# A change to a kernel

A Trainium2 kernel in raw Bass. Each change is traced through the code before it is run; then its result is given, and at the end why.

## The inputs

From the reference program:

~~~python
kernel_name = 'mk_xattn_ffn_d1_seqx_r8_5c8827'
~~~

The reference program's inputs, by name, type and shape:

~~~text
x: float32 [1, 1024, 128]
ctx_1024: float32 [1, 6404, 128]
L0_xattn_w_cq: float32 [128]
L0_xattn_b_cq: float32 []
L0_xattn_w_c: float32 [128]
L0_xattn_b_c: float32 []
L0_xattn_w_q: float32 [128]
L0_xattn_b_q: float32 []
L0_xattn_W_l: float32 [128, 512]
L0_xattn_b_l: float32 [128]
L0_ffn_wr: float32 [128, 8]
L0_ffn_br: float32 [8]
L0_ffn_w1: float32 [8, 128, 512]
L0_ffn_b1: float32 [8, 512]
L0_ffn_w2: float32 [8, 512, 128]
L0_ffn_b2: float32 [8, 128]
~~~

## The kernel

This version passes the check below. Parts that the changes do not touch are left out, as marked.

~~~python
import concourse.bass as bass
from concourse import mybir
from contextlib import ExitStack
import math
F32 = mybir.dt.float32
F16 = mybir.dt.float16
I32 = mybir.dt.int32
ACT = mybir.ActivationFunctionType
ALU = mybir.AluOpType
AX = mybir.AxisListType
P = 128
def build(nc, x, ctxT, w3, b3, wlT, b_l, wr, br, w1, b1, w2, b2, out):
    N, D = x.shape
    Q = ctxT.shape[1]
    E, _, F = w1.shape
    T = N // P
    QT = -(-Q // P)
    QP = QT * P
    FC = F // P
    CH = 512
    NCH = -(-Q // CH)
    GR = 2 * CH
    NG = -(-Q // GR)
    TW = GR // P
    TAILP = QP - (NG - 1) * GR
    QE = Q - (NG - 1) * GR
    GS = 16.0
    LIFT = 14 * math.log(2.0)
# ... lines 29 to 39 stand in the diff
    RING = 3
    FILLS = -(-NB // RING)
    BATCHES = ((0, 3), (3, 7), (7, 11), (11, NB))
    XRE = E * F + (F + D) + (F + D) // 2
    AHEAD = 5
    SLOTS = 8
    PARTS = 4
    BANKS = 3
# ... lines 48 to 53 left out
    with es:
        def sb(name, shape, dt=F32):
            return es.enter_context(nc.sbuf_tensor(name, shape, dt))
        def sem(name):
            return es.enter_context(nc.semaphore(name))
        tri = sb("tri", [P, E, E])
# ... lines 60 to 62 left out
        wp = sb("wp", [P, 4, E * F], F16)
# ... lines 64 to 67 left out
        S = sb("S", [P, SLOTS, GR])
# ... lines 69 to 78 left out
        ones = sb("ones", [P, P])
# ... lines 80 to 82 left out
        before = sb("before", [P, P], F16)
        ones16 = sb("ones16", [P, P], F16)
        stageT = sb("stageT", [P, Q])
# ... lines 86 to 103 left out
        eb = sb("eb", [P, T])
        es1 = sb("es1", [P, 1])
        warm = sb("warm", [P, 3])
        Bi = sb("Bi", [P, 1])
        q2c = sb("q2c", [P, 1])
# ... lines 109 to 122 stand in the diff
        qT_flat = qT[:, :, :, :].rearrange("p n a w -> p (n a w)")
        aT, caT = qT_flat[:, 0:2 * N].bitcast(F32), qT_flat[:, 2 * N:4 * N].bitcast(F32)
        pay = qT_flat[:, 4 * N:4 * N + 2 * T * ROW].bitcast(F32).rearrange("p (t w) -> p t w", w=ROW)
        at = [0]
        late = S[:, 3:SLOTS, :].rearrange("p s w -> p (s w)")
        def carve(n, dt=F32):
            at[0] += n
# ... lines 130 to 146 stand in the diff
        x2n = pay[:, :, 0:D]
# ... lines 148 to 158 stand in the diff
        psS = [es.enter_context(nc.psum_tensor(f"psS{i}", [P, GR], F32)) for i in range(BANKS)]
        psX = es.enter_context(nc.psum_tensor("psX", [P, CH], F32))
        psO = es.enter_context(nc.psum_tensor("psO", [P, CH], F32))
        psA = [psO, psX]
        x_landed = sem("x_landed")
# ... lines 164 to 211 left out
        x2n_ready = sem("x2n_ready")
# ... lines 213 to 216 left out
        chosen_ready = sem("chosen_ready")
        ranks_in_psum = sem("ranks_in_psum")
        dve_chain = sem("dve_chain")
        route_consts = sem("route_consts")
# ... lines 221 to 226 left out
        tokens_ready = sem("tokens_ready")
        experts_ready = sem("experts_ready")
        pos_ready = sem("pos_ready")
        rows_sent = sem("rows_sent")
        rows_landed = [sem(f"rows_landed{g}") for g in range(len(BATCHES))]
        rest_landed = [sem(f"rest_landed{g}") for g in range(len(BATCHES))]
        block_w_landed = [sem(f"block_w_landed{k}") for k in range(WSLOTS)]
        chosen_rows = sem("chosen_rows")
        xT_in_psum = sem("xT_in_psum")
        xT_high = sem("xT_high")
        xT_low = sem("xT_low")
        h_in_psum = sem("h_in_psum")
        h_high = sem("h_high")
        h_full = sem("h_full")
        h_low = sem("h_low")
        y_in_psum = sem("y_in_psum")
        y_part = sem("y_part")
        y_ready = sem("y_ready")
# ... lines 245 to 261 stand in the diff
        aT_psum = [psS[2][:, 0:CH], psS[2][:, CH:GR], psS[2][:, CH:GR], psO[:, 0:P]]
        z_psum = [psS[0][:, 0:CH], psS[1][:, 0:CH], psO[:, P:P + D]]
        x2T_psum = [psS[2][:, 0:CH], psS[2][:, CH:GR]]
# ... lines 265 to 271 stand in the diff
            w = cols(n, GR)[1] - n * GR
            buf = qT[:, n, :, :] if n < NG - 1 else qTend[:, :, :]
            return buf[:, 0, 0:w], buf[:, 1, 0:w]
        def rows_of(n):
            k = len(tiles(n))
# ... lines 277 to 296 left out
        def block_w(b):
            k = b % WSLOTS
            return spare[k // (WSLOTS // 2)][:, k % (WSLOTS // 2) * 4 * F:(k % (WSLOTS // 2) + 1) * 4 * F]\
                .rearrange("p (a f) -> p a f", f=F)
        @block.sync
        def _(sp):
            sp.dma_start(x_sb[:, :, :], x.rearrange("(t p) d -> p t d", p=P)).then_inc(x_landed, 16)
            for n in range(NG):
                a, b = cols(n, GR)
                sp.dma_start(stageT[:, a:b], ctxT[:, a:b]).then_inc(qT_landed[n], 16)
            sp.dma_start(blr[:, :], b_l.rearrange("(o d) -> o d", o=1).broadcast_to([P, D])).then_inc(late_landed, 16)
            sp.dma_start(brs[:, :], br.rearrange("(o d) -> o d", o=1).broadcast_to([P, E])).then_inc(late_landed, 16)
            sp.dma_start(wrs[:, :], wr).then_inc(late_landed, 16)
            sp.dma_start(wl[:, :, :], wlT.rearrange("(k p) o -> p k o", p=P)).then_inc(late_landed, 16)
            for n in (0, 2, 1, 3, 5, 4, 6):
                sp.wait_ge(qTh_ready, n + 1)
                if n in DVE_LOW:
                    sp.wait_ge(qTl_ready, DVE_LOW.index(n) + 1)
                else:
                    sp.wait_ge(qTl_pool_ready, POOL_LOW.index(n) + 1)
                src, dst = rows_of(n)
                sp.dma_start_transpose(dst, src).then_inc(qn_landed[n], 16)
            def transpose(t, e):
                wait_low(sp, t, e)
                if t > 0:
                    sp.wait_ge(pv_done, (t - 1) * NG + e + 1)
                src, _, _, dst = piece(t, e)
                sp.dma_start_transpose(dst, src).then_inc(pT_landed[e], 16)
# ... lines 325 to 328 left out
            def load_w2(k):
                n = E // H
                sp.dma_start(stageT[:, k * WC:(k + 1) * WC].rearrange("p (e k d) -> p e k d", k=FC, d=D),
                             w2[k * n:(k + 1) * n].rearrange("e (k p) d -> p e k d", p=P)).then_inc(w_landed[H + k], 16)
# ... lines 333 to 335 left out
            for r in (0, 32):
                sp.dma_start(b12f[r:r + E, 0:F], b1).then_inc(b12_landed, 16)
                sp.dma_start(b12f[r:r + E, F:F + D], b2).then_inc(b12_landed, 16)
            for e in range(1, NG):
                transpose(0, e)
            sp.dma_start(x_re, x.rearrange("(t p) d -> p t d", p=P)).then_inc(x_re_landed, 16)
# ... lines 342 to 350 left out
            sp.wait_ge(empty_ready, 2)
            for k in range(FILLS):
                k0, k1 = k * RING, min((k + 1) * RING, NB)
                sp.dma_start(xs[k0 * P:k1 * P, :].rearrange("(k p) w -> p k w", p=P),
                             empty[:, :].unsqueeze(1).broadcast_to([P, k1 - k0, ROW])).then_inc(slots_emptied, 16)
            expert_reg = [sp.alloc_register(f"expert{j}") for j in range(NB)]
            sp.wait_ge(w_low, T)
            sp.wait_ge(experts_ready, 1)
            sp.reg_load(expert_reg[0:FIRST], bexp[0:1, 0:FIRST])
# ... lines 360 to 366 stand in the diff
                sp.dma_start(rows[:, s0:s1, a:b],
# ... lines 368 to 397 stand in the diff
            nc.gpsimd.memset(ones[:, :], 1.0).then_inc(consts_ready, 1)
            pool.wait_ge(consts_ready, 2)
            nc.gpsimd.affine_select(out=idf[:, :], in_=idf[:, :], compare_op=ALU.not_equal, fill=1.0, base=0,
                                    pattern=[[-1, P]], channel_multiplier=1).then_inc(consts_ready, 1)
            nc.gpsimd.memset(qTend[:, :, :], 0.0).then_inc(consts_ready, 1)
            nc.gpsimd.memset(Ptail[:, :, :], 0.0).then_inc(consts_ready, 1)
            for n in POOL_LOW:
                pool.wait_ge(qTh_ready, n + 1)
                hi, lo = columns(n)
                for a in range(0, GR, CHUNK):
                    r = slice(a, a + CHUNK)
                    last = nc.gpsimd.tensor_tensor(lo[:, r], stageT[:, n * GR + a:n * GR + a + CHUNK], hi[:, r],
                                                   ALU.subtract)
# ... lines 411 to 414 left out
            def then(ins):
                step[0] += 1
                ins.then_inc(route_consts, 1)
                pool.wait_ge(route_consts, step[0])
            def numbers(dst, n, pattern, base=0):
# ... lines 420 to 426 stand in the diff
                                         pattern=[[1, E], [-1, E]], channel_multiplier=0))
            then(nc.gpsimd.memset(ones16[:, :], 1.0))
            then(nc.gpsimd.affine_select(out=before[:, :], in_=ones16[:, :], compare_op=ALU.is_gt, fill=0.0, base=0,
                                         pattern=[[1, P]], channel_multiplier=-1))
            then(nc.gpsimd.iota(token[:, :], pattern=[[P, T]], base=0, channel_multiplier=1))
            then(nc.gpsimd.tensor_copy(row_no[:, :], token[:, 0:1]))
            then(nc.gpsimd.tensor_scalar(row_no[32:64, :], row_no[32:64, :], -32.0, None, ALU.add))
            def low_piece(t, e):
                pool.wait_ge(high_done, t * NG + e + 1)
                _, hi, lo, _ = piece(t, e)
# ... lines 437 to 442 left out
            nc.gpsimd.tensor_scalar(g32[:, CH:N], cT[:, CH:N], vecs16[:, 0:1], vecs16[:, 1:2], ALU.mult,
                                    ALU.add).then_inc(late_g_ready, 1)
            pool.wait_ge(late_g_ready, 1)
            nc.gpsimd.tensor_copy(gh[:, CH:N], g32[:, CH:N]).then_inc(late_gh_ready, 1)
            pool.wait_ge(late_gh_ready, 1)
            nc.gpsimd.tensor_tensor(gl[:, CH:N], g32[:, CH:N], gh[:, CH:N], ALU.subtract).then_inc(late_gl_ready, 1)
            low_piece(0, 3)
            pool.wait_ge(b12_landed, 64)
            then(nc.gpsimd.memset(b12[:, :], 0.0))
            then(nc.gpsimd.tensor_copy(b12[0:E, :], b12f[0:E, :]))
            then(nc.gpsimd.tensor_copy(b12t[32:32 + E, :], b12f[32:32 + E, :]))
            nc.gpsimd.tensor_tensor(b12[32:32 + E, :], b12f[32:32 + E, :], b12t[32:32 + E, :],
                                    ALU.subtract).then_inc(b12_ready, 1)
            pool.wait_ge(b12_ready, 1)
            nc.gpsimd.memset(empty[:, :], 0.0).then_inc(empty_ready, 1)
# ... lines 458 to 467 stand in the diff
                pool.wait_ge(w_landed[n], 16)
                if n == H:
                    pool.wait_ge(w_low, H)
                for a in range(0, WC, CHUNK):
                    last = nc.gpsimd.tensor_copy(parts[:, 0, at + a:at + a + CHUNK], src[:, a:a + CHUNK])
                last.then_inc(w_high, 1)
                pool.wait_ge(w_high, n + 1)
                for a in range(0, WC, CHUNK):
                    last = nc.gpsimd.tensor_tensor(parts[:, 1, at + a:at + a + CHUNK], src[:, a:a + CHUNK],
                                                   parts[:, 0, at + a:at + a + CHUNK], ALU.subtract)
# ... lines 478 to 481 left out
            nc.gpsimd.tensor_tensor(x_re, x_re, blr[:, :].unsqueeze(1).broadcast_to([P, T, D]),
                                    ALU.add).then_inc(x_re_ready, 1)
# ... lines 484 to 486 left out
                low_piece(t, 3)
                for n in splits[t]:
                    split(n)
            for e in (1, 3, 5):
# ... lines 491 to 506 stand in the diff
                                        oob_is_err=False).then_inc(y_landed, 16)
            pool.wait_ge(y_landed, 16 * NB)
        @block.scalar
        def _(act):
# ... lines 511 to 516 left out
            nc.scalar.activation(warm[:, 0:1], ones[:, 0:1], ACT.Sqrt)
            deviation(1, 0, H)
            for n in range(NG):
# ... lines 520 to 523 left out
                nc.scalar.copy(columns(n)[0], stageT[:, a:b]).then_inc(qTh_ready, 1)
            act.wait_ge(cT_in_psum, 1)
            act.wait_ge(g_ready, 2)
            nc.scalar.copy(cT[:, 0:CH], cT_psum[0][:, :]).then_inc(cT_ready, 1)
# ... lines 528 to 533 left out
            nc.scalar.copy(cT[:, CH:N], cT_psum[1][:, :]).then_inc(cT_ready, 1)
# ... lines 535 to 539 left out
            def high(t, e):
# ... lines 541 to 548 left out
                _, hi, _, _ = piece(t, e)
                nc.scalar.copy(hi, slot(t, e)).then_inc(high_done, 1)
# ... lines 551 to 562 left out
            for t in range(H, TA):
                nc.scalar.activation(x2n[:, t, :], x1[:, t, :], ACT.Identity, bias=sc1[:, t:t + 1],
                                     scale=rstd[:, t:t + 1]).then_inc(x2n_act_ready, 1)
            for g, (a, b) in enumerate(((0, H), (H, TA))):
                act.wait_ge(x2T_in_psum, g + 1)
                nc.scalar.copy(x2T[:, a * P:b * P], x2T_psum[g][:, 0:(b - a) * P]).then_inc(x2T_ready, 1)
# ... lines 569 to 576 stand in the diff
                act.wait_ge(xT_in_psum, g + 1)
                nc.scalar.copy(xTp[:, 0, s0:s1, :], psXT[g % 2][:, 0:(s1 - s0) * P].rearrange("p (b w) -> p b w", w=P))\
                    .then_inc(xT_high, 1)
            def hidden(b):
                i = b % RING
                act.wait_ge(h_in_psum, b + 1)
                if b >= RING:
                    act.wait_ge(y_in_psum, b - RING + 1)
# ... lines 585 to 591 stand in the diff
                hidden(b)
        @block.vector
        def _(dve):
            chain = [0]
            def link(ins):
                chain[0] += 1
                ins.then_inc(dve_chain, 1)
                dve.wait_ge(dve_chain, chain[0])
# ... lines 600 to 607 left out
            def variance(t0, t1):
                r = slice(t0, t1)
                nc.vector.tensor_scalar(sc2[:, r], mv[:, r, 1], EPS, None, ALU.add).then_inc(var_ready, 1)
# ... lines 611 to 619 left out
            def normalise(src, dst, t0, t1, done):
                variance(t0, t1)
                deviation(t0, t1)
                for t in range(t0, t1):
                    nc.vector.tensor_scalar(dst[:, t, :], src[:, t, :], mv[:, t, 0:1], rstd[:, t:t + 1],
                                            ALU.subtract, ALU.mult).then_inc(done, 1)
# ... lines 626 to 629 left out
            nc.vector.tensor_scalar(vecs16[:, :], vecs[:, 0:2], GS, None, ALU.mult).then_inc(vecs16_ready, 1)
            dve.wait_ge(vecs16_ready, 1)
            nc.vector.tensor_copy(b3r[:, :], b3s[:, :].broadcast_to([3, T])).then_inc(g_ready, 1)
# ... lines 633 to 636 left out
            nc.vector.tensor_tensor(gl[:, 0:CH], g32[:, 0:CH], gh[:, 0:CH], ALU.subtract).then_inc(g_ready, 1)
            def low_qT(n):
# ... lines 639 to 641 left out
                nc.vector.tensor_tensor(lo, stageT[:, a:b], hi, ALU.subtract).then_inc(qTl_ready, 1)
            def scores(u, n):
                dve.wait_ge(scores_in_psum, u * NG + n + 1)
                past = u * (NG - 1) + n - SLOTS
                if past == -1:
                    dve.wait_ge(c_late_ready, T - H)
# ... lines 648 to 657 left out
            def row_max(u):
                dve.wait_ge(scores_out, (u + 1) * NG)
                nc.vector.tensor_reduce(out=mx[:, u:u + 1], in_=mxp[:, :], axis=AX.X, op=ALU.max).then_inc(max_parts, 1)
                dve.wait_ge(max_parts, u + 1)
                nc.vector.tensor_scalar(negb[:, u:u + 1], mx[:, u:u + 1], -1.0, LIFT,
                                        ALU.mult, ALU.add).then_inc(negb_ready, 1)
            def low(t, e):
# ... lines 665 to 667 left out
                _, hi, lo, _ = piece(t, e)
                nc.vector.tensor_tensor(lo, slot(t, e), hi, ALU.subtract).then_inc(low_done, 1)
            def attended(t):
                acc = psA[t % 2]
                nc.vector.tensor_reduce(out=Ls[:, :], in_=Lp[:, t * NG:(t + 1) * NG], axis=AX.X,
                                        op=ALU.add).then_inc(o_small, 1)
# ... lines 674 to 677 left out
                nc.vector.tensor_scalar(otmp[:, :], acc[:, 0:D], Li[:, :], None, ALU.mult).then_inc(o_small, 1)
                dve.wait_ge(o_small, 3 * t + 3)
                nc.vector.scalar_tensor_tensor(out=a_sb[:, t * D:(t + 1) * D], in0=acc[:, D:2 * D],
                                               scalar=Li[:, :], in1=otmp[:, :], op0=ALU.mult,
                                               op1=ALU.add).then_inc(o_out, 1)
# ... lines 683 to 690 left out
            nc.vector.scalar_tensor_tensor(out=sc1[:, H:T], in0=mv[:, H:T, 0], scalar=-1.0, in1=rstd[:, H:T],
                                           op0=ALU.mult, op1=ALU.mult).then_inc(shift_ready, 1)
# ... lines 693 to 698 left out
            for u in range(1, T):
# ... lines 700 to 708 left out
                if u == 1:
                    dve.wait_ge(row_term_in_psum, 1)
                    nc.vector.tensor_copy(row_term[:, :], psX[:, 0:T]).then_inc(row_term_ready, 1)
            low(T - 2, NG - 1)
            def transposed(g):
# ... lines 714 to 718 left out
                nc.vector.tensor_tensor(caT[:, a:b], aT[:, a:b], cT[:, a:b], ALU.mult).then_inc(caT_ready, 1)
# ... lines 720 to 730 left out
            nc.vector.tensor_reduce(out=m1[:, :], in_=Mrow[:, :], axis=AX.X, op=ALU.max).then_inc(m1_ready, 1)
# ... lines 732 to 734 left out
            nc.vector.tensor_reduce(out=m2[:, :], in_=psS[1][0:1, 0:P], axis=AX.X, op=ALU.max).then_inc(m2_ready, 1)
            transposed(0)
            dve.wait_ge(top_in_psum, 1)
            nc.vector.tensor_scalar(nM[:, :], psS[0][:, CH:CH + 1], -1.0, None, ALU.mult).then_inc(nM_ready, 1)
# ... lines 739 to 745 left out
            nc.vector.scalar_tensor_tensor(out=wc2[:, :], in0=wl[:, 3, :], scalar=q2c[:, :], in1=wl[:, 0, :],
                                           op0=ALU.mult, op1=ALU.add).then_inc(wc2_ready, 1)
# ... lines 748 to 756 left out
            nc.vector.scalar_tensor_tensor(out=sc1[:, H:TA], in0=mv[:, H:TA, 0], scalar=-1.0, in1=rstd[:, H:TA],
                                           op0=ALU.mult, op1=ALU.mult).then_inc(shift_ready, 1)
            for t in range(H):
                nc.vector.tensor_scalar(x2n[:, t, :], x1[:, t, :], mv[:, t, 0:1], rstd[:, t:t + 1],
                                        ALU.subtract, ALU.mult).then_inc(x2n_ready, 1)
            attended(T - 1)
            transposed(3)
            iob = iota_e[:, :].unsqueeze(1)
            def best(logits, t0, t1):
                n, r = t1 - t0, slice(t0, t1)
                io = iob.broadcast_to([P, n, E])
                logit = logits.rearrange("p (t e) -> p t e", e=E)
                link(nc.vector.tensor_reduce(out=rmx[:, r], in_=logit, axis=AX.X, op=ALU.max))
                link(nc.vector.tensor_tensor(cand[:, r, :], logit,
                                             rmx[:, r].unsqueeze(2).broadcast_to([P, n, E]), ALU.is_lt))
                link(nc.vector.scalar_tensor_tensor(out=cand[:, r, :], in0=cand[:, r, :], scalar=float(E), in1=io,
                                                    op0=ALU.mult, op1=ALU.add))
                link(nc.vector.tensor_reduce(out=rmx[:, r], in_=cand[:, r, :], axis=AX.X, op=ALU.min))
                return io, rmx[:, r].unsqueeze(2).broadcast_to([P, n, E])
# ... lines 776 to 786 stand in the diff
                                         nblk[:, :].unsqueeze(1).broadcast_to([P, E, E]), ALU.mult))
# ... lines 788 to 808 stand in the diff
                nc.vector.tensor_tensor(xTp[:, 1, s0:s1, :],
                                        psXT[g % 2][:, 0:(s1 - s0) * P].rearrange("p (b w) -> p b w", w=P),
                                        xTp[:, 0, s0:s1, :], ALU.subtract).then_inc(xT_low, 1)
            def hidden_low(b):
                i = b % RING
                dve.wait_ge(h_full, b + 1)
                nc.vector.tensor_tensor(hp[:, i, 1, :], hf[:, i, :], hp[:, i, 0, :], ALU.subtract).then_inc(h_low, 1)
# ... lines 816 to 841 stand in the diff
                if b >= 1:
                    finish_half(b - 1)
# ... lines 844 to 855 stand in the diff
            def turn_c(h):
                for t in range(h * H, (h + 1) * H):
                    if h == 0:
                        pe.wait_ge(c_ready, t + 1)
                    else:
                        pe.wait_ge(c_late_ready, t - H + 1)
                    last = nc.tensor.transpose(cT_psum[h][:, (t - h * H) * P:(t - h * H + 1) * P], c_sb[:, t, :],
# ... lines 863 to 865 left out
            def scores(u, c):
# ... lines 867 to 870 left out
                dst = bank(u, n)[:, (c % 2) * CH:(c % 2) * CH + b - a]
# ... lines 872 to 904 left out
            for c in range(NCH):
                if c % 2 == 0 and c // 2 in DVE_LOW:
                    pe.wait_ge(qTl_ready, DVE_LOW.index(c // 2) + 1)
                elif c % 2 == 0:
                    pe.wait_ge(qTl_pool_ready, POOL_LOW.index(c // 2) + 1)
# ... lines 910 to 933 left out
            def linear_a(g):
# ... lines 935 to 939 left out
                for t in range(t0, t1):
                    k = t // H if t < T - 1 else 2
                    dst = z_psum[k][:, (t - GROUPS[k][0]) * D:(t - GROUPS[k][0] + 1) * D]
                    r = slice(t * P, (t + 1) * P)
                    nc.tensor.matmul(dst, aT[:, r], wl[:, 1, :], start=(t == GROUPS[k][0]), stop=False,
                                     skip_group_check=True)
# ... lines 946 to 953 left out
            def turn_x2():
                for g, (t0, t1) in enumerate(((0, H), (H, TA))):
                    if g == 0:
                        pe.wait_ge(x2n_ready, H)
                    else:
                        pe.wait_ge(x2n_act_ready, TA - H)
# ... lines 960 to 963 left out
            def router():
                pe.wait_ge(late_landed, 16 * NLATE)
                nc.tensor.matmul(router_psum.rearrange("p (t e) -> p t e", e=E), ones[0:1, :],
                                 brs[0:1, :].unsqueeze(1).broadcast_to([1, TA, E]), start=True, stop=False,
                                 skip_group_check=True)
# ... lines 969 to 985 left out
            nc.tensor.transpose(psS[1][0:1, 0:P], m1[:, :], idf[:, :]).then_inc(m1T_in_psum, 1)
# ... lines 987 to 1004 left out
                weighted(T - 1, e)
            turn_x2()
            turn_a(3)
            router()
# ... lines 1009 to 1015 stand in the diff
                                 oneh[:, t, :].unsqueeze(1).broadcast_to([P, TA - 1 - t, E]),
                                 start=False, stop=(t == TA - 2), skip_group_check=True)
# ... lines 1018 to 1061 stand in the diff
            def down(b):
                i = b % RING
                if b >= RING:
                    pe.wait_ge(y_ready, b - RING + 1)
                pe.wait_ge(h_high, b + 1)
                for f in range(FC):
                    nc.tensor.matmul(psY[i].rearrange("p (a d) -> p a d", a=2), hp[:, i, 0, f * P:(f + 1) * P],
                                     weights(b)[:, 2:4, f * P:(f + 1) * P],
                                     start=(f == 0), stop=False, skip_group_check=True)
                nc.tensor.matmul(psY[i][:, 0:D], bias_rows(b), b12[:, F:F + D], start=False, stop=False, skip_group_check=True)
                pe.wait_ge(h_low, b + 1)
                for f in range(FC):
                    last = nc.tensor.matmul(psY[i][:, 0:D], hp[:, i, 1, f * P:(f + 1) * P],
                                            weights(b)[:, 2, f * P:(f + 1) * P],
                                            start=False, stop=(f == FC - 1), skip_group_check=True)
                last.then_inc(y_in_psum, 1)
# ... lines 1078 to 1096 stand in the diff
    import concourse.bacc as _bacc
    from concourse import mybir as _mybir
    from concourse.bass_utils import run_bass_kernel_spmd as _run
    a = {k: _np.asarray(v) for k, v in inputs.items()}
    arrays = {
        "in_x": a["x"][0],
        "in_ctxT": a["ctx_1024"][0].T,
        "in_w3": _np.stack([a["L0_xattn_w_cq"], a["L0_xattn_w_q"], a["L0_xattn_w_c"]], axis=1),
# ... lines 1105 to 1122 left out
~~~

## The check

Each version is built for the chip and then run in the instruction-level simulator with its race detector on. The run must end, and the outputs must be finite and agree with the reference within bounds. A version can fail by a data race, a semaphore race, a deadlock, NaN or inf, wrong values, a read of memory that it has not written, or a refusal by the build. The simulator fills memory that was never written with NaN and refuses most reads of bytes that still belong to an earlier tile.

## Change 1, to the kernel above

~~~diff
--- before.py
+++ after.py
@@ -29,11 +29,10 @@
     EPS = 1e-5
     WC = E * F // (T // 2)
     TA = T - 1
-    NB = TA + E - 1
-    NBLK = E + NB
-    ROUTE_CONSTS = 19
+    NB = T + E - 1
+    ROUTE_CONSTS = 16
     WSLOTS = 12
-    FIRST = 2
+    FIRST = 4
     NSMALL, NLATE = 2, 4
     ROW = 2 * D + 1
     NOWHERE = 1 << 20
@@ -109,14 +108,13 @@
         wrs = sb("wrs", [P, E])
         brs = sb("brs", [P, E])
         iota_e = sb("iota_e", [P, E])
-        kedge = sb("kedge", [P, E, TA])
+        kedge = sb("kedge", [P, E, T])
         slot_no = sb("slot_no", [P, NB, E])
         row_no = sb("row_no", [P, 1])
         token = sb("token", [P, T], I32)
         wc2 = gh[:, 0:2 * D].bitcast(F32)
         x_re = stageT[:, XRE:XRE + N].rearrange("p (t d) -> p t d", d=D)
         b12 = stageT[:, XRE + N:XRE + N + (F + D) // 2].bitcast(F16)
-        pick = stageT[:, E * F:E * F + E * P // 2].bitcast(F16).rearrange("p (e w) -> p e w", w=P)
         empty = stageT[:, E * F + E * P // 2:E * F + E * P // 2 + ROW]
         ints = stageT[:, XRE - NB * E:XRE].bitcast(I32)
         w1raw = w2p[:, :, :].rearrange("p a n -> p (a n)").bitcast(F32)
@@ -130,17 +128,19 @@
             got = late[:, at[0] - n:at[0]]
             return got.bitcast(dt) if dt != F32 else got
         rows = carve(NB * ROW).rearrange("p (b w) -> p b w", w=ROW)
-        more = carve(E * TA).rearrange("p (a b) -> p a b", b=TA)
+        more = carve(E * T).rearrange("p (a b) -> p a b", b=T)
         below = carve(E * E).rearrange("p (a b) -> p a b", b=E)
         rank = carve(TA * E).rearrange("p (a b) -> p a b", b=E)
         cand = carve(T * E).rearrange("p (a b) -> p a b", b=E)
-        mask = carve(E)
-        chosen = carve(NB // 2, F16)
+        chosen = carve((NB + 1) // 2, F16)
         past = carve(NB * E).rearrange("p (a b) -> p a b", b=E)
-        oneh = carve(TA * E // 2, F16).rearrange("p (a b) -> p a b", b=E)
+        hit = carve(NB * E).rearrange("p (a b) -> p a b", b=E)
+        oneh = carve(T * E // 2, F16).rearrange("p (a b) -> p a b", b=E)
         nblk, sblk, eblk = carve(E), carve(E), carve(E)
-        posf, rmx, bexpf = carve(TA), carve(T), carve(NB)
-        pos, bexp = carve(TA, I32), carve(NB, I32)
+        nall, extra, ahead, shift = carve(E), carve(E), carve(E), carve(E)
+        place, over, opened, worth = carve(E), carve(E), carve(E), carve(E)
+        posf, rmx, bexpf, fix = carve(T), carve(T), carve(NB), carve(NB)
+        pos, bexp, bexp_all = carve(T, I32), carve(NB, I32), carve(NB, I32)
         parts_ring = Phl[:, :, :, :].rearrange("p r a w -> p (r a w)")
         spare = [PT[:, :, :].rearrange("p j c -> p (j c)"), qn[:, :, :].rearrange("p j d -> p (j d)")]
         hp = parts_ring[:, 0:RING * 2 * F].rearrange("p (r a f) -> p r a f", r=RING, a=2)
@@ -148,11 +148,10 @@
         x1 = pay[:, :, D:2 * D]
         x2T = S[:, 0, :]
         hf = parts_ring[:, RING * 2 * F:RING * 4 * F].bitcast(F32).rearrange("p (r f) -> p r f", f=F)
-        xTp = S[:, 1:3, :].rearrange("p r w -> p (r w)")[:, 0:(NB + 1) * P].bitcast(F16)\
+        xTp = S[:, 1:3, :].rearrange("p r w -> p (r w)")[:, 0:NB * P].bitcast(F16)\
             .rearrange("p (a b w) -> p a b w", a=2, w=P)
         yf = stageT[:, 0:NB * D].rearrange("p (b d) -> p b d", d=D)
         yt = stageT[:, NB * D:(NB + RING) * D].rearrange("p (r d) -> p r d", d=D)
-        y7 = stageT[:, (NB + RING) * D:(NB + RING + E) * D].rearrange("p (e d) -> p e d", d=D)
         x_sb = S[:, SLOTS - 1, :].rearrange("p (t d) -> p t d", d=D)
         b12f = stageT[0:40, E * F:E * F + F + D]
         b12t = stageT[0:40, E * F + F + D:E * F + F + D + (F + D) // 2].bitcast(F16)
@@ -245,17 +244,17 @@
         y_landed = sem("y_landed")
         x7T_in_psum = sem("x7T_in_psum")
         x7T_ready = sem("x7T_ready")
-        x7T_high = sem("x7T_high")
-        x7T_low = sem("x7T_low")
         router7_in_psum = sem("router7_in_psum")
-        mask_ready = sem("mask_ready")
-        out7_landed = sem("out7_landed")
+        chosen7_ready = sem("chosen7_ready")
+        ranks7_in_psum = sem("ranks7_in_psum")
+        pos7_ready = sem("pos7_ready")
+        last_sent = sem("last_sent")
         xs = nc.dram_tensor("rows_by_expert", [NB * P, ROW], F32).ap()
         block = es.enter_context(nc.Block())
         psH = [psS[i][:, 0:CH] for i in range(RING)]
         psY = [psS[i][:, CH:CH + 2 * D] for i in range(RING)]
         psXT = [psX, psO]
-        X_TURN = [E - 1, E + 1] + [E + s0 - 3 for s0, _ in BATCHES[2:]]
+        X_TURN = [0, 1] + [s0 - 3 for s0, _ in BATCHES[2:]]
         H = T // 2
         GROUPS = ((0, H), (H, T - 1), (T - 1, T))
         TURNS = ((0, H), (H, T - 2), (T - 2, T - 1), (T - 1, T))
@@ -265,7 +264,9 @@
         cT_psum = [psO, psX]
         router_psum = psS[0][:, CH:CH + TA * E]
         rank_psum, count_psum = psS[0][:, 0:TA * E], psS[1][:, 0:E]
-        x7T_psum, router7_psum = psO[:, 2 * P:3 * P], psX[:, 0:E]
+        both7_psum = psX[:, 0:2 * E]
+        rank7_psum, count7_psum = psX[:, 0:E], psX[:, E:2 * E]
+        x7T_psum, router7_psum = psO[:, 2 * P:3 * P], psS[1][:, 2 * E:3 * E]
         POOL_LOW = (0, 2, 3, 5)
         DVE_LOW = [n for n in range(NG) if n not in POOL_LOW]
         def columns(n):
@@ -360,7 +361,7 @@
             ex = [sp.snap(r, min_val=0, max_val=E - 1) for r in expert_reg[0:FIRST]]
             def fetch(b):
                 if b >= WSLOTS:
-                    sp.wait_ge(y_in_psum, E + b - WSLOTS + 1)
+                    sp.wait_ge(y_in_psum, b - WSLOTS + 1)
                 sp.dma_start(block_w(b), wp[:, :, bass.ds(ex[b] * F, F)]).then_inc(block_w_landed[b % WSLOTS], 16)
             def block_rows(g, a, b, done):
                 s0, s1 = BATCHES[g]
@@ -368,30 +369,28 @@
                              xs[s0 * P:s1 * P, a:b].rearrange("(b p) w -> p b w", p=P)).then_inc(done[g], 16)
             for b in range(FIRST):
                 fetch(b)
-            sp.reg_load(expert_reg[FIRST:NB], bexp[0:1, FIRST:NB])
+            sp.wait_ge(experts_ready, 2)
+            sp.reg_load(expert_reg[FIRST:NB], bexp_all[0:1, FIRST:NB])
             ex += [sp.snap(r, min_val=0, max_val=E - 1) for r in expert_reg[FIRST:NB]]
             sp.wait_ge(rows_sent, 16 * TA)
+            sp.wait_ge(last_sent, 16)
             block_rows(0, 0, D, rows_landed)
             block_rows(1, 0, D, rows_landed)
-            fetch(2)
+            fetch(4)
             block_rows(0, D, ROW, rest_landed)
-            fetch(3)
+            fetch(5)
             block_rows(1, D, ROW, rest_landed)
-            fetch(4)
-            fetch(5)
+            fetch(6)
             block_rows(2, 0, D, rows_landed)
-            fetch(6)
+            fetch(7)
             block_rows(2, D, ROW, rest_landed)
-            fetch(7)
             fetch(8)
+            fetch(9)
             block_rows(3, 0, D, rows_landed)
-            fetch(9)
+            fetch(10)
             block_rows(3, D, ROW, rest_landed)
-            for b in range(10, NB):
+            for b in range(11, NB):
                 fetch(b)
-            sp.wait_ge(y_ready, E)
-            sp.dma_start(out[TA * P:N, :], y7[:, E - 1, :]).then_inc(out7_landed, 16)
-            sp.wait_ge(out7_landed, 16)
         @block.gpsimd
         def _(pool):
             nc.gpsimd.memset(idf[:, :], 0.0).then_inc(consts_ready, 1)
@@ -420,7 +419,7 @@
                 then(nc.gpsimd.iota(ints[:, 0:n], pattern=pattern, base=base, channel_multiplier=0))
                 then(nc.gpsimd.tensor_copy(dst, ints[:, 0:n]))
             numbers(iota_e[:, :], E, [[1, E]])
-            numbers(kedge[:, :, :].rearrange("p e k -> p (e k)"), E * TA, [[0, E], [P, TA]])
+            numbers(kedge[:, :, :].rearrange("p e k -> p (e k)"), E * T, [[0, E], [P, T]])
             numbers(slot_no[:, :, :].rearrange("p b e -> p (b e)"), NB * E, [[P, NB], [0, E]])
             then(nc.gpsimd.memset(tri[:, :, :], float(P)))
             then(nc.gpsimd.affine_select(out=tri[:, :, :], in_=tri[:, :, :], compare_op=ALU.is_gt, fill=0.0, base=0,
@@ -458,10 +457,6 @@
             pool.wait_ge(empty_ready, 1)
             nc.gpsimd.iota(empty[:, 2 * D:ROW].bitcast(I32), pattern=[[0, 1]], base=NOWHERE,
                            channel_multiplier=0).then_inc(empty_ready, 1)
-            then(nc.gpsimd.memset(pick[:, :, :], 0.0))
-            for r in (0, 32):
-                then(nc.gpsimd.affine_select(out=pick[:, :, :], in_=pick[:, :, :], compare_op=ALU.not_equal, fill=1.0,
-                                             base=-r, pattern=[[-1, E], [0, P]], channel_multiplier=1))
             def split(n):
                 parts, raw, at = (w1p, w1raw, n * WC) if n < H else (w2p, stageT, (n - H) * WC)
                 src = raw[:, at:at + WC]
@@ -491,16 +486,20 @@
                 low_piece(T - 1, e)
             pool.wait_ge(x2n_ready, H)
             pool.wait_ge(x2n_act_ready, TA - H)
-            nc.gpsimd.tensor_copy(pay[:, 0:TA, 2 * D:ROW].bitcast(I32),
-                                  token[:, 0:TA].unsqueeze(2)).then_inc(tokens_ready, 1)
+            nc.gpsimd.tensor_copy(pay[:, :, 2 * D:ROW].bitcast(I32),
+                                  token[:, :].unsqueeze(2)).then_inc(tokens_ready, 1)
             pool.wait_ge(tokens_ready, 1)
             pool.wait_ge(slots_emptied, 16 * FILLS)
             pool.wait_ge(pos_ready, 1)
             for t in range(TA):
                 pool.indirect_dma_start(out=xs, out_offset=bass.IndirectOffsetOnAxis(ap=pos[:, t:t + 1], axis=0),
                                         in_=pay[:, t, :], in_offset=None).then_inc(rows_sent, 16)
+            pool.wait_ge(x2n_ready, H + 1)
+            pool.wait_ge(pos7_ready, 1)
+            pool.indirect_dma_start(out=xs, out_offset=bass.IndirectOffsetOnAxis(ap=pos[:, TA:T], axis=0),
+                                    in_=pay[:, TA, :], in_offset=None).then_inc(last_sent, 16)
             for b in range(NB):
-                pool.wait_ge(y_ready, E + b + 1)
+                pool.wait_ge(y_ready, b + 1)
                 pool.indirect_dma_start(out=out, out_offset=bass.IndirectOffsetOnAxis(
                                             ap=rows[:, b, 2 * D:ROW].bitcast(I32), axis=0),
                                         in_=yf[:, b, :], in_offset=None, bounds_check=N - 1,
@@ -569,8 +568,6 @@
             deviation(4, TA, T)
             nc.scalar.activation(warm[:, 2:3], es1[:, :], ACT.Gelu)
             act.wait_ge(x7T_in_psum, 1)
-            nc.scalar.copy(xTp[:, 0, NB, :], x7T_psum).then_inc(x7T_high, 1)
-            act.wait_ge(x7T_low, 1)
             nc.scalar.copy(x2T[:, TA * P:N], x7T_psum).then_inc(x7T_ready, 1)
             def x_high(g):
                 s0, s1 = BATCHES[g]
@@ -585,7 +582,7 @@
                     act.wait_ge(h_low, b - RING + 1)
                 nc.scalar.activation(hp[:, i, 0, :], psH[i], ACT.Gelu).then_inc(h_high, 1)
                 nc.scalar.activation(hf[:, i, :], psH[i], ACT.Gelu).then_inc(h_full, 1)
-            for b in range(NBLK):
+            for b in range(NB):
                 for g, (s0, _) in enumerate(BATCHES):
                     if b == X_TURN[g]:
                         x_high(g)
@@ -776,11 +773,11 @@
             dve.wait_ge(route_consts, ROUTE_CONSTS)
             dve.wait_ge(router_in_psum, 1)
             io, first = best(router_psum, 0, TA)
-            nc.vector.tensor_tensor(oneh[:, :, :], io, first, ALU.is_equal).then_inc(chosen_ready, 1)
+            nc.vector.tensor_tensor(oneh[:, 0:TA, :], io, first, ALU.is_equal).then_inc(chosen_ready, 1)
             residual(2)
             statistics(x1, TA, T)
             dve.wait_ge(ranks_in_psum, 1)
-            link(nc.vector.tensor_tensor(more[:, :, :], count_psum.unsqueeze(2).broadcast_to([P, E, TA]),
+            link(nc.vector.tensor_tensor(more[:, :, :], count_psum.unsqueeze(2).broadcast_to([P, E, T]),
                                          kedge[:, :, :], ALU.is_gt))
             link(nc.vector.tensor_reduce(out=nblk[:, :], in_=more[:, :, :], axis=AX.X, op=ALU.add))
             link(nc.vector.tensor_tensor(below[:, :, :], tri[:, :, :],
@@ -788,21 +785,49 @@
             link(nc.vector.tensor_reduce(out=sblk[:, :], in_=below[:, :, :], axis=AX.X, op=ALU.add))
             link(nc.vector.tensor_tensor(rank[:, :, :], rank_psum.rearrange("p (t e) -> p t e", e=E),
                                          sblk[:, :].unsqueeze(1).broadcast_to([P, TA, E]), ALU.add))
-            link(nc.vector.tensor_tensor(rank[:, :, :], rank[:, :, :], oneh[:, :, :], ALU.mult))
-            link(nc.vector.tensor_reduce(out=posf[:, :], in_=rank[:, :, :], axis=AX.X, op=ALU.add))
-            nc.vector.tensor_copy(pos[:, :], posf[:, :]).then_inc(pos_ready, 1)
+            link(nc.vector.tensor_tensor(rank[:, :, :], rank[:, :, :], oneh[:, 0:TA, :], ALU.mult))
+            link(nc.vector.tensor_reduce(out=posf[:, 0:TA], in_=rank[:, :, :], axis=AX.X, op=ALU.add))
+            nc.vector.tensor_copy(pos[:, 0:TA], posf[:, 0:TA]).then_inc(pos_ready, 1)
             normalise(x1, x2n, TA, T, x2n_ready)
             link(nc.vector.scalar_tensor_tensor(out=eblk[:, :], in0=nblk[:, :], scalar=float(P), in1=sblk[:, :],
                                                 op0=ALU.mult, op1=ALU.add))
             link(nc.vector.tensor_tensor(past[:, :, :], eblk[:, :].unsqueeze(1).broadcast_to([P, NB, E]),
                                          slot_no[:, :, :], ALU.is_le))
-            dve.wait_ge(x7T_high, 1)
-            nc.vector.tensor_tensor(xTp[:, 1, NB, :], x7T_psum, xTp[:, 0, NB, :], ALU.subtract).then_inc(x7T_low, 1)
             link(nc.vector.tensor_reduce(out=bexpf[:, :], in_=past[:, :, :], axis=AX.X, op=ALU.add))
             nc.vector.tensor_scalar(bexp[:, :], bexpf[:, :], float(E - 1), None, ALU.min).then_inc(experts_ready, 1)
-            dve.wait_ge(route_consts, ROUTE_CONSTS)
-            link(nc.vector.tensor_scalar(bexpf[:, :], bexpf[:, :], float(E - 1), None, ALU.min))
-            nc.vector.tensor_scalar(chosen[:, :], bexpf[:, :], row_no[:, :], None, ALU.is_equal).then_inc(chosen_rows, 1)
+            dve.wait_ge(router7_in_psum, 1)
+            io, first = best(router7_psum, TA, T)
+            nc.vector.tensor_tensor(oneh[:, TA:T, :], io, first, ALU.is_equal).then_inc(chosen7_ready, 1)
+            dve.wait_ge(ranks7_in_psum, 1)
+            link(nc.vector.tensor_tensor(more[:, :, :], count7_psum.unsqueeze(2).broadcast_to([P, E, T]),
+                                         kedge[:, :, :], ALU.is_gt))
+            link(nc.vector.tensor_reduce(out=nall[:, :], in_=more[:, :, :], axis=AX.X, op=ALU.add))
+            link(nc.vector.tensor_tensor(extra[:, :], nall[:, :], nblk[:, :], ALU.subtract))
+            link(nc.vector.tensor_tensor(below[:, :, :], tri[:, :, :],
+                                         extra[:, :].unsqueeze(1).broadcast_to([P, E, E]), ALU.mult))
+            link(nc.vector.tensor_reduce(out=ahead[:, :], in_=below[:, :, :], axis=AX.X, op=ALU.add))
+            link(nc.vector.scalar_tensor_tensor(out=shift[:, :], in0=ahead[:, :], scalar=eblk[:, E - 1:E],
+                                                in1=eblk[:, :], op0=ALU.add, op1=ALU.subtract))
+            link(nc.vector.tensor_tensor(place[:, :], rank7_psum, sblk[:, :], ALU.add))
+            link(nc.vector.tensor_tensor(over[:, :], place[:, :], eblk[:, :], ALU.is_ge))
+            link(nc.vector.tensor_tensor(over[:, :], over[:, :], shift[:, :], ALU.mult))
+            link(nc.vector.tensor_tensor(place[:, :], place[:, :], over[:, :], ALU.add))
+            link(nc.vector.tensor_tensor(place[:, :], place[:, :], oneh[:, TA, :], ALU.mult))
+            link(nc.vector.tensor_reduce(out=posf[:, TA:T], in_=place[:, :], axis=AX.X, op=ALU.add))
+            nc.vector.tensor_copy(pos[:, TA:T], posf[:, TA:T]).then_inc(pos7_ready, 1)
+            link(nc.vector.tensor_scalar(opened[:, :], ahead[:, :], eblk[:, E - 1:E], None, ALU.add))
+            link(nc.vector.scalar_tensor_tensor(out=worth[:, :], in0=iota_e[:, :], scalar=-float(E), in1=extra[:, :],
+                                                op0=ALU.add, op1=ALU.mult))
+            link(nc.vector.tensor_tensor(hit[:, :, :], opened[:, :].unsqueeze(1).broadcast_to([P, NB, E]),
+                                         slot_no[:, :, :], ALU.is_equal))
+            link(nc.vector.tensor_tensor(hit[:, :, :], hit[:, :, :],
+                                         worth[:, :].unsqueeze(1).broadcast_to([P, NB, E]), ALU.mult))
+            link(nc.vector.tensor_reduce(out=fix[:, :], in_=hit[:, :, :], axis=AX.X, op=ALU.add))
+            link(nc.vector.tensor_tensor(fix[:, :], fix[:, :], bexpf[:, :], ALU.add))
+            nc.vector.tensor_scalar(bexp_all[:, :], fix[:, :], float(E - 1), None, ALU.min).then_inc(experts_ready, 1)
+            link(nc.vector.tensor_scalar(fix[:, :], fix[:, :], float(E - 1), None, ALU.min))
+            nc.vector.tensor_scalar(chosen[:, 0:NB], fix[:, :], row_no[:, :], None, ALU.is_equal)\
+                .then_inc(chosen_rows, 1)
             def x_low(g):
                 s0, s1 = BATCHES[g]
                 dve.wait_ge(xT_high, g + 1)
@@ -816,26 +841,14 @@
             def finish_half(b):
                 dve.wait_ge(y_in_psum, b + 1)
                 half, t = psY[b % RING][:, D:2 * D], yt[:, b % RING, :]
-                if b >= E:
-                    g = [s0 <= b - E < s1 for s0, s1 in BATCHES].index(True)
-                    dve.wait_ge(rest_landed[g], 16)
-                    nc.vector.tensor_tensor(t, half, rows[:, b - E, D:2 * D], ALU.add).then_inc(y_part, 1)
-                    return
-                dve.wait_ge(mask_ready, 1)
-                dve.wait_ge(y_ready, b)
-                nc.vector.scalar_tensor_tensor(out=t, in0=half, scalar=mask[:, b:b + 1],
-                                               in1=x1[:, TA, :] if b == 0 else y7[:, b - 1, :],
-                                               op0=ALU.mult, op1=ALU.add).then_inc(y_part, 1)
+                dve.wait_ge(rest_landed[[s0 <= b < s1 for s0, s1 in BATCHES].index(True)], 16)
+                nc.vector.tensor_tensor(t, half, rows[:, b, D:2 * D], ALU.add).then_inc(y_part, 1)
             def finish(b):
                 dve.wait_ge(y_in_psum, b + 1)
                 dve.wait_ge(y_part, b + 1)
                 half, t = psY[b % RING][:, 0:D], yt[:, b % RING, :]
-                if b >= E:
-                    nc.vector.tensor_tensor(yf[:, b - E, :], half, t, ALU.add).then_inc(y_ready, 1)
-                    return
-                nc.vector.scalar_tensor_tensor(out=y7[:, b, :], in0=half, scalar=mask[:, b:b + 1], in1=t,
-                                               op0=ALU.mult, op1=ALU.add).then_inc(y_ready, 1)
-            for b in range(NBLK):
+                nc.vector.tensor_tensor(yf[:, b, :], half, t, ALU.add).then_inc(y_ready, 1)
+            for b in range(NB):
                 for g, (s0, _) in enumerate(BATCHES):
                     if b == X_TURN[g]:
                         x_low(g)
@@ -844,12 +857,8 @@
                 hidden_low(b)
                 if b >= 1:
                     finish(b - 1)
-                if b == 0:
-                    dve.wait_ge(router7_in_psum, 1)
-                    io, first = best(router7_psum, TA, T)
-                    nc.vector.tensor_tensor(mask[:, :].unsqueeze(1), io, first, ALU.is_equal).then_inc(mask_ready, 1)
-            finish_half(NBLK - 1)
-            finish(NBLK - 1)
+            finish_half(NB - 1)
+            finish(NB - 1)
         @block.tensor
         def _(pe):
             pe.wait_ge(consts_ready, 3)
@@ -1009,7 +1018,7 @@
             linear_a(3)
             linear_c(2)
             pe.wait_ge(chosen_ready, 1)
-            nc.tensor.matmul(rank_psum, before[:, :], oneh[:, :, :].rearrange("p t e -> p (t e)"),
+            nc.tensor.matmul(rank_psum, before[:, :], oneh[:, 0:TA, :].rearrange("p t e -> p (t e)"),
                              start=True, stop=False, skip_group_check=True)
             for t in range(TA - 1):
                 nc.tensor.matmul(rank_psum[:, (t + 1) * E:TA * E], ones16[:, :],
@@ -1018,44 +1027,56 @@
             for t in range(TA):
                 last = nc.tensor.matmul(count_psum, ones16[:, :], oneh[:, t, :], start=(t == 0), stop=(t == TA - 1))
             last.then_inc(ranks_in_psum, 1)
+            for t in range(TA):
+                nc.tensor.matmul(both7_psum.rearrange("p (a e) -> p a e", a=2), ones16[:, :],
+                                 oneh[:, t, :].unsqueeze(1).broadcast_to([P, 2, E]), start=(t == 0), stop=False,
+                                 skip_group_check=True)
+            filler = ones[:, :].bitcast(F16)
+            def fill(n):
+                for _ in range(n):
+                    nc.tensor.matmul(psS[2][:, 0:CH], filler[:, 0:P],
+                                     filler.unsqueeze(1).broadcast_to([P, 2, 2 * P]), start=True, stop=True)
+            fill(8)
             pe.wait_ge(x2n_ready, H + 1)
             nc.tensor.transpose(x7T_psum, x2n[:, TA, :], idf[:, :]).then_inc(x7T_in_psum, 1)
-            def router_last():
-                pe.wait_ge(x7T_ready, 1)
-                nc.tensor.matmul(router7_psum, ones[0:1, :], brs[0:1, :], start=True, stop=False)
-                nc.tensor.matmul(router7_psum, x2T[:, TA * P:N], wrs[:, :], start=False, stop=True)\
-                    .then_inc(router7_in_psum, 1)
+            pe.wait_ge(x7T_ready, 1)
+            nc.tensor.matmul(router7_psum, ones[0:1, :], brs[0:1, :], start=True, stop=False)
+            nc.tensor.matmul(router7_psum, x2T[:, TA * P:N], wrs[:, :], start=False, stop=True)\
+                .then_inc(router7_in_psum, 1)
+            pe.wait_ge(chosen7_ready, 1)
+            nc.tensor.matmul(rank7_psum, before[:, :], oneh[:, TA, :], start=False, stop=True, skip_group_check=True)
+            nc.tensor.matmul(count7_psum, ones16[:, :], oneh[:, TA, :], start=False, stop=True,
+                             skip_group_check=True).then_inc(ranks7_in_psum, 1)
+            fill(14)
+            pe.wait_ge(rows_sent, 16 * TA)
+            fill(6)
+            pe.wait_ge(last_sent, 16)
+            fill(8)
             def turn(g):
                 s0, s1 = BATCHES[g]
                 pe.wait_ge(rows_landed[g], 16)
-                if g == 0:
-                    pe.wait_ge(mask_ready, 1)
                 if g >= 2:
                     pe.wait_ge(xT_low, g - 1)
                 for b in range(s0, s1):
                     last = nc.tensor.transpose(psXT[g % 2][:, (b - s0) * P:(b - s0 + 1) * P], rows[:, b, 0:D], idf[:, :])
                 last.then_inc(xT_in_psum, 1)
             def weights(b):
-                return wp[:, :, b * F:(b + 1) * F] if b < E else block_w(b - E)
+                return block_w(b)
             def bias_rows(b):
-                return pick[:, b, :] if b < E else chosen[:, b - E:b - E + 1].broadcast_to([P, P])
+                return chosen[:, b:b + 1].broadcast_to([P, P])
             def up(b):
-                i, j = b % RING, b - E if b >= E else NB
-                if b >= E:
-                    g = [s0 <= j < s1 for s0, s1 in BATCHES].index(True)
-                    pe.wait_ge(xT_low, g + 1)
-                    pe.wait_ge(block_w_landed[j % WSLOTS], 16 * (j // WSLOTS + 1))
-                    pe.wait_ge(chosen_rows, 1)
-                else:
-                    pe.wait_ge(x7T_low, 1)
+                i = b % RING
+                pe.wait_ge(xT_low, [s0 <= b < s1 for s0, s1 in BATCHES].index(True) + 1)
+                pe.wait_ge(block_w_landed[b % WSLOTS], 16 * (b // WSLOTS + 1))
+                pe.wait_ge(chosen_rows, 1)
                 if b >= RING:
                     pe.wait_ge(h_full, b - RING + 1)
                 for f in range(FC):
                     dst = psH[i][:, f * P:(f + 1) * P]
                     w_h, w_l = (weights(b)[:, a, f * P:(f + 1) * P] for a in range(2))
-                    nc.tensor.matmul(dst, w_h, xTp[:, 0, j, :], start=True, stop=False)
-                    nc.tensor.matmul(dst, w_h, xTp[:, 1, j, :], start=False, stop=False)
-                    nc.tensor.matmul(dst, w_l, xTp[:, 0, j, :], start=False, stop=False)
+                    nc.tensor.matmul(dst, w_h, xTp[:, 0, b, :], start=True, stop=False)
+                    nc.tensor.matmul(dst, w_h, xTp[:, 1, b, :], start=False, stop=False)
+                    nc.tensor.matmul(dst, w_l, xTp[:, 0, b, :], start=False, stop=False)
                     last = nc.tensor.matmul(dst, b12[:, f * P:(f + 1) * P],
                                             bias_rows(b), start=False, stop=True)
                 last.then_inc(h_in_psum, 1)
@@ -1078,19 +1099,16 @@
             pe.wait_ge(b12_ready, 1)
             pe.wait_ge(route_consts, ROUTE_CONSTS)
             pe.wait_ge(w_low, T)
+            turn(0)
             up(0)
-            router_last()
+            turn(1)
             up(1)
-            for b in range(NBLK):
-                if b == E - 2:
-                    turn(0)
+            for b in range(NB):
                 for g, (s0, _) in enumerate(BATCHES):
-                    if g >= 2 and b == E + s0 - 5:
+                    if g >= 2 and b == s0 - 5:
                         turn(g)
-                if b + 2 < NBLK:
+                if b + 2 < NB:
                     up(b + 2)
-                if b == E - 2:
-                    turn(1)
                 down(b)
 def kernel(**inputs):
     import numpy as _np
~~~

### Trace

1. The hunks, in order.
 - Sizes: `NB = T + E - 1`, `ROUTE_CONSTS` 19 to 16, `FIRST` 2 to 4, `NBLK` gone.
 - `kedge` grows to T edges; `pick` is gone.
 - Carvings in `late`: T-wide `more`, `oneh`, `pos`, `posf`; new `hit`, `nall` to `worth`, `fix`, `bexp_all`; `mask` gone.
 - `xTp` holds NB blocks; `y7` is gone.
 - Semaphores: four leave, four arrive. `X_TURN` changes.
 - PSUM: `both7_psum` in psX; `router7_psum` moves to psS[1] columns 2E:3E.
 - SP: fetch order, a new source (`bexp_all`) for the second `reg_load`, a wait on `last_sent`, no direct store of tile 7.
 - Pool: tokens for all tiles, a last scatter, no `pick`.
 - ACT: no `x7T_high`, loop over NB.
 - DVE: routing of the last tile, simpler finishes.
 - PE: `both7`, fillers, last ranks, uniform blocks.

2. Sizes. The printed uses fit T=8, E=8, D=128, F=512, NG=7. So NB=15, ROW=257, FILLS=5. The worst block total is 8+7=15, so NB suffices. `BATCHES` ends (11, 15): four blocks × 128 = 512 columns, exactly one bank of psX or psO.

3. `ROUTE_CONSTS`: `numbers` makes two `then` calls three times (6). Then tri memset and select, ones16, before, token and two for row_no give 13. The `b12` memset and two copies give 16. The three `pick` calls left, so the constant matches.

4. Does `late` still fit? It has 5×1024=5120 floats. rows 3855, more 64, below 64, rank 56, cand 64, chosen 8, past 120, hit 120, oneh 32, the three block vectors 24, eight new vectors 64, posf/rmx/bexpf/fix 46, pos/bexp/bexp_all 38: 4555. It fits, but it passes 4096 and so enters slot 7, which the old total (4067) did not. `x_sb` lies there, and so does a score piece of the last tile.

5. Is slot 7 dead at the first DVE write? By `past = u * (NG - 1) + n - SLOTS`, tile 7's pieces are 42 to 47 and use slots 2 to 7; slot 7 is e=5. `x_sb` was overwritten by scores long before. Piece (7,5) is read by ACT in `high` and by pool in `low_piece(T - 1, e)`. The first late write is in `best(router_psum, 0, TA)`, after `attended(T - 1)`. That consumes PE's product over all pieces, which needs the transposes; `transpose` first calls `wait_low`. The body of `attended`'s wait is left out, but it reads the finished accumulator. The readers precede the write.

6. Other regions. `chosen` has 8 floats, 16 halves, used as `chosen[:, 0:NB]`. `xTp` needs 1920 of 2048 floats. In stageT, `yf` and `yt` end at 18×128=2304, below 4096. `ints` is 4936 to 5056; `empty` is 4608 to 4865. They do not meet. `kedge` and `slot_no` grow by 8 floats each.

7. Tokens. The copy now touches tile 7's column: half-element 4096+2(7·257+256)=8206, inside qT group n=4. Could PE still read it for scores? Pool has just done `low_piece(T - 1, e)` with e=5, which waits `high_done`; that follows the score copy of (7,5), hence PE's earlier (7,4) matmul, given rising order. The order loop is left out, but matmuls complete in program order by the Trainium skill's TensorE page. x1 and x2n of tile 7 are disjoint bytes.

8. PE up to the last router. `both7` starts psX at t=0, after `chosen_ready`, which DVE raises after `attended(7)` last read psX (psA[1]). Bits are set on columns 0 to 15; `rank7` and `count7` use `start=False` and add. No other matmul touches psX between: x7T goes to psO, router7 to psS[1], fillers to psS[2]. The PSUM page's warning about two `first_mm` in one bank × quadrant therefore does not bite.

9. `router7_psum` shares a bank with `count_psum`. Its `start=True` clears bits, not data, and nothing accumulates there again. Could DVE still be reading count_psum? PE waits `x2n_ready` H+1 and `x7T_ready`; DVE's linked `more` precedes `normalise`. No collision.

10. `fill`: `ones` as F16 has 256 halves, alternating 0 and 1.875: finite and written. The stationary is 128 columns, the moving 2×256=512. The output is 2-D against a 3-D moving operand, the form that `rank_psum[:, (t + 1) * E:TA * E]` already uses. Its bank was last read as `x2T_psum[0]` by ACT; `router()` on PE has already consumed x2T. The readers of `aT_psum[1]`, `aT_psum[2]` and `x2T_psum[1]` use the second bank of psS[2]. `up(2)` rewrites it later with `start=True`.

11. Arithmetic. `extra = nall - nblk` is 0 or 1, since 128 more tokens add at most one block. `ahead` is the exclusive sum times P, and `opened = ahead + eblk[E-1]` is the appended slot. A token with `place >= eblk` moves by opened − eblk, right also for an expert without earlier blocks. For appended slots bexpf is 8, and `worth` = (e−8)·extra gives 8+e−8=e; experts with equal `opened` but extra 0 add nothing. At least seven blocks exist after 896 tokens, so `bexp` is final for slots 0 to 3.

12. DVE hazards. Each dependent step is inside `link`, which waits on its own count. `bexp_all` reads `fix` and the next instruction rewrites it in place: a write after a read with no wait between them. `tensor_copy(pos[:, TA:T], ...)` has no DVE reader. `place` has one PSUM input.

13. Scatter. The last `indirect_dma_start` waits `x2n_ready` H+1, `pos7_ready`, tokens and emptied slots. x1 of tile 7 precedes its normalised copy. SP waits 16·7 on `rows_sent` and 16 on `last_sent`, both full totals. PE's `turn(0)` overwrites psX only after `rows_landed[0]`, which follows `pos7_ready`, hence DVE's reads of rank7 and count7. psO is free after `x7T_ready`.

14. Deadlock. SP waits `experts_ready` 2: DVE needs router7 from PE, which needs x7T from ACT; none waits on a later SP item. Loop: PE does turn(0), up(0), turn(1), up(1), then up(2), down(0). ACT does x_high(0), hidden(0), x_high(1), hidden(1). DVE does x_low(0), hidden_low(0), x_low(1), finish_half(0). turn(2) at b=2 needs `xT_low` 1; up(7) at b=5 needs 3, given by x_low(2) at DVE b=4, which needs only down(2) at the latest. turn(3) at b=6 needs 2; up(11) at b=9 needs x_low(3) at b=8. Every wait points back.

15. Fetches: 0–3, then 4 to 14, each once. fetch(12) waits `y_in_psum` 1, and down(0) needs nothing after it. `up(12)` waits 32 on its slot. Fetches 2 and 3 move earlier into PT, but `experts_ready` already follows the last weighted matmul.

16. Output: tile 7 now leaves through its scattered rows with its token; empty slots carry NOWHERE and are dropped by `bounds_check`. `finish_half` waits `rest_landed`, so pool's read of the index follows through `y_ready`.

17. No fault was found. The riskiest new access is the writing of carvings beyond 4096 into slot 7; `attended(T - 1)` before `best(router_psum, 0, TA)` closes it. Unseen order in the left-out lines is the remaining doubt. Forecast: the version passes.

Verdict before the run: it passes the check (chance of passing: 86 in 100).

### Result

The version passed the check. It also gave the right result on a Trainium2 chip.

## Why change 1 passed

A near version failed with a data race:

~~~text
RaceCondition: Single-core race (core 0)
WRITE(rows_by_expert) without proper synchronization with prior op WRITE(rows_by_expert) that updates rows_sent to 16, but this WRITE only waited on rows_sent >= 0. Both are SDMA packets (numbered per (queue, engine) ring, over the whole run, in the order their producers registered them): prior is packet #0 on SWDGE queue 0 (qPoolDynamic) engine 5; current is packet #7 on SWDGE queue 0 (qPoolDynamic) engine 0: different SDMA engines of one queue, and nothing but a waited semaphore orders packets across engines. Remedy: wait the earlier DMA's semaphore before issuing the later one, or keep ever [cut]
[cut]
~~~

From that version to this one (the hunks that bear on the fault; 4 others are left out):

~~~diff
--- before.py
+++ after.py
@@ -264,6 +265,7 @@
         router_psum = psS[0][:, CH:CH + TA * E]
         rank_psum, count_psum = psS[0][:, 0:TA * E], psS[1][:, 0:E]
-        rank7_psum, count7_psum = psX[:, 2 * E:3 * E], psX[:, 4 * E:5 * E]
-        x7T_psum, router7_psum = psO[:, 2 * P:3 * P], psX[:, 0:E]
+        both7_psum = psX[:, 0:2 * E]
+        rank7_psum, count7_psum = psX[:, 0:E], psX[:, E:2 * E]
+        x7T_psum, router7_psum = psO[:, 2 * P:3 * P], psS[1][:, 2 * E:3 * E]
         POOL_LOW = (0, 2, 3, 5)
         DVE_LOW = [n for n in range(NG) if n not in POOL_LOW]
@@ -1025,10 +1029,7 @@
             last.then_inc(ranks_in_psum, 1)
             for t in range(TA):
-                nc.tensor.matmul(rank7_psum, ones16[:, :], oneh[:, t, :], start=(t == 0), stop=False,
+                nc.tensor.matmul(both7_psum.rearrange("p (a e) -> p a e", a=2), ones16[:, :],
+                                 oneh[:, t, :].unsqueeze(1).broadcast_to([P, 2, E]), start=(t == 0), stop=False,
                                  skip_group_check=True)
-            for t in range(TA):
-                nc.tensor.matmul(count7_psum, ones16[:, :], oneh[:, t, :], start=(t == 0), stop=False,
-                                 skip_group_check=True)
-            nc.tensor.matmul(router7_psum, ones[0:1, :], brs[0:1, :], start=True, stop=False, skip_group_check=True)
             filler = ones[:, :].bitcast(F16)
             def fill(n):
@@ -1040,6 +1041,7 @@
             nc.tensor.transpose(x7T_psum, x2n[:, TA, :], idf[:, :]).then_inc(x7T_in_psum, 1)
             pe.wait_ge(x7T_ready, 1)
-            nc.tensor.matmul(router7_psum, x2T[:, TA * P:N], wrs[:, :], start=False, stop=True,
-                             skip_group_check=True).then_inc(router7_in_psum, 1)
+            nc.tensor.matmul(router7_psum, ones[0:1, :], brs[0:1, :], start=True, stop=False)
+            nc.tensor.matmul(router7_psum, x2T[:, TA * P:N], wrs[:, :], start=False, stop=True)\
+                .then_inc(router7_in_psum, 1)
             pe.wait_ge(chosen7_ready, 1)
             nc.tensor.matmul(rank7_psum, before[:, :], oneh[:, TA, :], start=False, stop=True, skip_group_check=True)
~~~

The easiest place to break is the PSUM bank `psX`. The Trainium skill says a `first_mm` matmul clears the has-written bits of the whole 2 KiB bank on the quadrants it writes, and that a matmul without it then overwrites where the bit is clear.

In the near version `rank7_psum`, `count7_psum` and `router7_psum` all lay in `psX`, and each opened with its own start. The starts of `count7_psum` and `router7_psum` cleared the earlier bits, so the later `start=False` matmuls on tile 7 replaced the sums of tiles 0 to 6. Tile 7's `place` then ignored earlier tokens and named rows already assigned.

The message fits. The prior write raises `rows_sent` to 16, so it is tile 0's scatter. The current one, packet #7, is likely tile 7's; the message does not name the instruction. Nothing waited on `rows_sent` between the scatters.

Here one matmul over `both7_psum` with `start=(t == 0)` opens both sums at once, and the router moves to `psS[1][:, 2 * E:3 * E]`. Scatters still overlap in flight without waits on one another, but correct ranks keep their rows distinct. `last_sent` separates completion counts; it does not order scatters against each other.

The trace in hindsight. The forecast was right. Step 8 decided it: one start opens both sums and the router's start lands in another bank. Step 11 adds the slot arithmetic that keeps rows distinct. Step 13 checked the scatter's waits without saying that the unordered scatters are safe only because their rows differ, which is where the near version failed.

No step's conclusion is false. Step 12 is loose about `oneh`: the write of `oneh[:, TA:T, :]`, like that of `oneh[:, 0:TA, :]`, is not inside `link`; DVE's later read of `oneh[:, TA, :]` is ordered by the wait on `ranks7_in_psum`, which follows `chosen7_ready`. The recounts agree: 16 constants, 4555 carved floats against 4067 before, half-element 8206 in group 4.

Step 2 inferred its shapes; steps 5 and 7 leaned on left-out wait and order lines. The pass settles the doubts left in those steps for this run, and the chip result agrees.

To carry over. When several accumulation groups stay open in one PSUM bank, check that no later start lands in that bank before the last `start=False` matmul. Where such sums become scatter positions, check that unordered scatters still name distinct rows.
